# A change to a kernel

A Trainium2 kernel in raw Bass. Each change is traced through the code before it is run; then its result is given, and at the end why.

## The inputs

From the reference program:

~~~python
kernel_name = 'mk_recurrent_d1_jaxref_r8_073b31'
_drawn_inputs = setup_inputs
def setup_inputs(seed: int=0):
    np.random.seed(seed)
    _w = jnp.asarray
    def _L0_attn_setup():
        import jax, jax.numpy as jnp
        import numpy as np
        D_MODEL = 256
        NHEAD = 16
        LN_EPS = 1e-05
        key = jax.random.key(seed)
        ks = jax.random.split(key, 6)
        scale = 1.0 / np.sqrt(D_MODEL)
        return {'x': jax.random.normal(ks[0], (4, 512, D_MODEL), dtype=jnp.float32), 'Wq': jax.random.normal(ks[1], (D_MODEL, D_MODEL), dtype=jnp.float32) * scale, 'Wv': jax.random.normal(ks[2], (D_MODEL, D_MODEL), dtype=jnp.float32) * scale, 'Wg': jax.random.normal(ks[3], (D_MODEL, D_MODEL), dtype=jnp.float32) * scale, 'Wo': jax.random.normal(ks[4], (D_MODEL, D_MODEL), dtype=jnp.float32) * scale, 'beta': jnp.full((NHEAD,), -0.2, dtype=jnp.float32), 'ln_g': jnp.ones((D_MODEL,), dtype=jnp.float32), 'ln_b': jnp.zeros((D_MODEL,), dtype=jnp.float32)}
    _L0_attn_in = _L0_attn_setup()
    def _L0_ffn_setup():
        import jax, jax.numpy as jnp
        import numpy as np
        NUM_EXPERTS = 8
        TOP_K = 2
        key = jax.random.key(seed)
        ks = jax.random.split(key, 5)
        B, L, D, H = (2, 256, 256, 512)
        return {'layer_input': jax.random.normal(ks[0], (B, L, D), jnp.float32), 'router_weight': jax.random.normal(ks[1], (NUM_EXPERTS, D), jnp.float32) * 0.02, 'w_in': jax.random.normal(ks[2], (NUM_EXPERTS, 2 * H, D), jnp.float32) * 0.02, 'w_out': jax.random.normal(ks[3], (NUM_EXPERTS, D, H), jnp.float32) * 0.02, 'bias': jax.random.normal(ks[4], (D,), jnp.float32) * 0.02}
    _L0_ffn_in = _L0_ffn_setup()
    _d = {'L0_attn_x': _L0_attn_in['x'], 'L0_attn_Wq': _L0_attn_in['Wq'], 'L0_attn_Wv': _L0_attn_in['Wv'], 'L0_attn_Wg': _L0_attn_in['Wg'], 'L0_attn_Wo': _L0_attn_in['Wo'], 'L0_attn_beta': _L0_attn_in['beta'], 'L0_attn_ln_g': _L0_attn_in['ln_g'], 'L0_attn_ln_b': _L0_attn_in['ln_b'], 'L0_ffn_router_weight': _L0_ffn_in['router_weight'], 'L0_ffn_w_in': _L0_ffn_in['w_in'], 'L0_ffn_w_out': _L0_ffn_in['w_out'], 'L0_ffn_bias': _L0_ffn_in['bias']}
    _x0 = _d['L0_attn_x']
    _d['L0_attn_x'] = jax.random.normal(jax.random.fold_in(jax.random.key(seed), 1), (8, 512, 256), dtype=_x0.dtype)
    del _x0
    return _d
def setup_inputs(seed=0):
    import zlib
    import numpy as np
    out = dict(_drawn_inputs(seed))
    spreads = {'L0_attn_beta': (-0.20000000298023224, 0.6),
     'L0_attn_ln_g': (1.0, 0.6),
     'L0_attn_ln_b': (0.0, 0.8)}
    factors = {'L0_attn_Wq': 6.976,
     'L0_attn_Wv': 6.883,
     'L0_attn_Wg': 7.312,
     'L0_attn_Wo': 6.877,
     'L0_ffn_router_weight': 8.0,
     'L0_ffn_w_in': 8.0,
     'L0_ffn_w_out': 8.0,
     'L0_ffn_bias': 37.82}
    for name, (base, spread) in spreads.items():
        noise = np.random.default_rng([zlib.crc32(name.encode()), seed]).standard_normal(out[name].shape)
        drawn = base * np.exp(spread * noise) if base else spread * noise
        out[name] = jnp.asarray(drawn.astype(out[name].dtype))
    for name, factor in factors.items():
        out[name] = (out[name] * factor).astype(out[name].dtype)
    return out
~~~

## The kernel

This version passes the check below. Parts that the changes do not touch are left out, as marked.

~~~python
from contextlib import ExitStack
import numpy as np
import concourse.bass as bass
from concourse import mybir
F32, F16, I32 = mybir.dt.float32, mybir.dt.float16, mybir.dt.int32
ALU, ACT, AX = mybir.AluOpType, mybir.ActivationFunctionType, mybir.AxisListType
P = 128
B, S, D = 8, 512, 256
T = B * S
NT = T // P
KD = D // P
TPC = S // P
CH = B
NH = 16
E, HID, TOPK = 8, 512, 2
KH = HID // P
BLOCK = 256
SB = BLOCK // P
PAIRS = TOPK * T // BLOCK
SINGLES = E - 1
BLOCKS = PAIRS + SINGLES
UNIT_ROWS = P
LIST = PAIRS + E
REGION = T + BLOCK
SLOTS = E * REGION + BLOCK
META = 4
ROW = D + META
EW = KD * 2 * HID + KH * D
W_CHUNKS = CH - 2
PIECES = 4
PIECE = E * EW // (W_CHUNKS * PIECES)
STAGES = 4
X_EARLY = 7
AHEAD = 4
GROUPS = 2
GT = NT // GROUPS
GC = CH // GROUPS
WSCALE = 16.0
EPS = 1e-5
MASKED = -3.0e38
ROWS_OUT = T + P
N_SCATTERS = TOPK * NT
SCATTERS_FIRST = 14
SCATTERS_EACH = 8
POOL_ADDS = (1, 3, 5)
def repeat(eng, peeled, end, stride, body):
    for i in range(0, peeled, stride):
        body(i)
    with eng.Fori(peeled, end - stride + 1, stride) as i:
        body(i)
def units(b):
    return SB if not isinstance(b, int) or b < PAIRS else 1
def units_before(b, i):
    if not isinstance(b, int):
        return b if i == 0 else b - 1
    return sum(units(a) for a in range(i, b, 2))
def units_upto(b, i):
    if not isinstance(b, int):
        return b + 2 if i == 0 else b + 1
    return sum(units(a) for a in range(i, b + 1, 2))
def scatters_other(b, i):
    if not isinstance(b, int):
        return b if i == 0 else b + 1
    return sum(units(a) for a in range(1 - i, b, 2))
def build(nc, x, wq, wv, wg, wo, beta, ln_g, ln_b, router, w_exp, bias, out):
    ctx = ExitStack()
    with ctx:
        def sb(name, shape, dt=F32):
            return ctx.enter_context(nc.sbuf_tensor(name, shape, dt))
        def sem(name):
            return ctx.enter_context(nc.semaphore(name))
        slots_dram = nc.dram_tensor("slots_dram", (SLOTS, ROW), F32).ap()
        y_dram = nc.dram_tensor("y_dram", (ROWS_OUT, D), F32).ap()
# ... lines 74 to 82 left out
        WORK = 5 * KD * S + STAGES * PIECE
        work = sb("work", [P, WORK])
        at = [0]
        def part(raw, words):
            at[0] += words
            return raw[:, at[0] - words:at[0]]
        def recurrence_buffers(raw):
            n = KD * S
            return (part(raw, n).rearrange("p (m n) -> p m n", m=KD),
                    part(raw, n).rearrange("p (m n) -> p m n", m=KD),
                    part(raw, n // 2).bitcast(F16).rearrange("p (m n) -> p m n", m=KD),
                    part(raw, n // 2).bitcast(F16).rearrange("p (m n) -> p m n", m=KD))
# ... lines 95 to 102 left out
        slot_in = [part(rows_raw, SB * D).rearrange("p (s d) -> p s d", d=D) for _ in range(2)]
        split16 = [part(rows_raw, SB * D).bitcast(F16).rearrange("p (s h d) -> p s h d", s=SB, h=2)
                   for _ in range(2)]
# ... lines 106 to 114 left out
        ys = [part(rows_raw, SB * D).rearrange("p (s d) -> p s d", d=D) for _ in range(2)]
# ... lines 116 to 126 left out
        def x_of(c):
            return (x_early[:, c * TPC:(c + 1) * TPC, :] if c < X_EARLY else
                    x_late[:, (c - X_EARLY) * TPC:(c - X_EARLY + 1) * TPC, :])
        at[0] = (E - 3) * EW // 2
        def routing(shape, dims, dt=F32, words=None):
            a = part(w_raw, (words or int(np.prod(shape))))
            a = a.bitcast(dt) if dt is not F32 else a
            return a.rearrange(f"p ({' '.join(dims)}) -> p {' '.join(dims)}", **dict(zip(dims, shape)))
# ... lines 135 to 173 left out
        bankA, bankB, bankC, bankD = [
            ctx.enter_context(nc.psum_tensor(f"bank{n}", [P, 2, 512], F32)) for n in "ABCD"]
        AB = [bankA, bankB]
# ... lines 177 to 179 left out
        def silu_ps(c):
            return (bankA, bankB, bankC, bankD)[c % 4]
        def gt_ps(i):
            return AB[i][:, 0, :].rearrange("p (m n) -> p m n", m=KH)
        def flat(a):
            return a.rearrange("p m n -> p (m n)")
# ... lines 186 to 198 left out
        blocks_ready, rows_scattered, pads_filled = map(
            sem, ("blocks_ready", "rows_scattered", "pads_filled"))
# ... lines 201 to 204 left out
        w_ready, gate_ready, p_ready, p_hi_ready, p_lo_ready, s_ready = map(
            sem, ("w_ready", "gate_ready", "p_ready", "p_hi_ready", "p_lo_ready", "s_ready"))
# ... lines 207 to 210 left out
        slot_hi_ready, slot_lo_ready, h_ps, y_ps, y_sb = map(
            sem, ("slot_hi_ready", "slot_lo_ready", "h_ps", "y_ps", "y_sb"))
# ... lines 213 to 229 left out
        def _(sp):
            def load_x(g):
                for i in range(2):
                    if not isinstance(g, int) or g >= 2:
                        sp.wait_ge(x_loaded[i], g * 8)
                    sp.dma_start(xst[:, bass.ds(g * TPC + i * TPC, TPC), :],
                                 x_v[:, bass.ds(g * TPC + i * TPC, TPC), :]).then_inc(x_loaded[i], 16)
            repeat(sp, 2, CH, 2, load_x)
            def load_w(c):
                for i in range(PIECES):
                    if not isinstance(c, int) or c * PIECES + i >= STAGES:
                        sp.wait_ge(w_lo_ready, c * PIECES + (i + 1 - STAGES))
                    sp.dma_start(wst[:, i % STAGES, :], w_exp_v[:, bass.ds(c * PIECES + i, 1), :].rearrange(
                        "p a w -> p (a w)")).then_inc(wst_loaded[i % STAGES], 16)
# ... lines 244 to 259 left out
            sp.wait_ge(pads_filled, 16 * (E + 1))
            sp.wait_ge(rows_scattered, 16 * N_SCATTERS)
            def load_slots(b, i):
                row = sp.value_load(blk_row[0:1, bass.ds(b, 1)], min_val=0, max_val=E * REGION // P)
                sp.dma_start(slot_in[i][:, 0:units(b), :], slots_v[:, bass.ds(row, units(b)), 0:D])\
                  .then_inc(slot_loaded[i], 16)
            def load_meta(b, i):
                if not isinstance(b, int) or b >= 2:
                    sp.wait_ge(meta_ready, b - 1)
                row = sp.value_load(blk_row[0:1, bass.ds(b, 1)], min_val=0, max_val=E * REGION // P)
                sp.dma_start(meta_in[i], slots_v[:, bass.ds(row, SB), D:ROW]).then_inc(meta_loaded[i], 16)
            def transpose_slots(b, i):
                sp.wait_ge(slot_lo_ready, b + 1)
                if isinstance(b, int) and b >= PAIRS + 2:
                    sp.wait_ge(one_h_ps, b - PAIRS - 1)
                elif not isinstance(b, int) or b >= 2:
                    sp.wait_ge(h_ps, b * 2 - 2)
                if not isinstance(b, int) or 2 <= b < BLOCKS - 2:
                    load_slots(b + 2, i)
                for s in range(units(b)):
                    sp.dma_start_transpose(xT[i][:, :, s * P:s * P + P],
                                           split16[i][:, s, :, :].rearrange("p h d -> p (h d)"))\
                      .then_inc(xt_loaded[i], 16)
# ... lines 283 to 290 left out
            def next_slots(b, i):
                transpose_slots(b, i)
                if not isinstance(b, int) or 3 <= b < PAIRS + 1:
                    load_meta(b - 1, 1 - i)
# ... lines 295 to 330 left out
        def _(pool):
            n = [0]
            def step(ins):
                n[0] += 1
                ins.then_inc(pool_step, 1)
                pool.wait_ge(pool_step, n[0])
# ... lines 337 to 350 left out
            def rstd(i, var_ready, count, out_ready):
                pool.wait_ge(var_ready, count)
                if out_ready is x_rstd:
                    pool.tensor_scalar(stat[i][:, 2, :], mv[i][:, :, 0], -1.0, None, ALU.mult)
                    step(pool.tensor_scalar(stat[i][:, 0, :], mv[i][:, :, 1], EPS, None, ALU.add))
                step(pool.tensor_tensor(stat[i][:, 1, :], stat[i][:, 0, :], neg_half[:, :], ALU.pow))
                pool.tensor_tensor(stat[i][:, 2, :], stat[i][:, 2, :], stat[i][:, 1, :],
                                   ALU.mult).then_inc(out_ready, 1)
# ... lines 359 to 364 left out
            for a, pairs, odds in ((pair_of, (0, [[1, PAIRS]]), (PAIRS, [[1, E // 2], [0, 2]])),
                                   (odd_of, (SINGLES, [[1, PAIRS]]), (0, [[1, E]])),
                                   (unit_of, (0, [[SB, PAIRS]]), (SB * PAIRS, [[1, E]]))):
                for part_of, (first, pattern) in ((a[:, 0:PAIRS], pairs), (a[:, PAIRS:LIST], odds)):
                    pool.iota(part_of, pattern, base=first, channel_multiplier=0,
                              allow_small_or_imprecise_dtypes=True)
            step(pool.memset(n_pair[:, E:E + 1], 0.0))
            pool.iota(region[:, :], [[REGION, E]], base=0, channel_multiplier=0,
                      allow_small_or_imprecise_dtypes=True)
            step(pool.memset(seg[:, :, :], 1.0))
            step(pool.memset(seg[:, :, 0:1], 0.0))
# ... lines 376 to 380 left out
            scatters = [(pos_i[k][:, t:t + 1], rows[:, t, :]) for t in range(NT) for k in range(TOPK)]
            def scatter(first, end):
                for a in range(first, end):
                    slot, row = scatters[a]
                    if a % (TOPK * GT) == 0:
                        pool.wait_ge(routed, a // (TOPK * GT) + 1)
                    pool.indirect_dma_start(
                        out=slots_dram, out_offset=bass.IndirectOffsetOnAxis(slot, 0),
                        in_=row, in_offset=None,
                        bounds_check=SLOTS - 1, oob_is_err=False).then_inc(rows_scattered, 16)
            done = SCATTERS_FIRST
            scatter(0, done)
            for c in range(CH):
                if c >= 1:
                    pool.wait_ge(z_ready, c)
                rstd(0, y_var, c + 1, y_rstd)
                end = min(done + SCATTERS_EACH, N_SCATTERS)
                scatter(done, end)
                done = end
            n_meta = n[0]
            def meta(b, i, first):
                pool.wait_ge(meta_loaded[i], b * 8 + 16 if i == 0 else b * 8 + 8)
                if not first:
                    pool.wait_ge(y_sb, b - 1)
                e_b = blk_e[:, bass.ds(b, 1)].to_broadcast([P, SB])
                pool.tensor_tensor(is_first[i][:, :], meta_in[i][:, :, 0], e_b, ALU.subtract)\
                    .then_inc(pool_step, 1)
                pool.wait_ge(pool_step, b * 3 + n_meta + 1)
# ... lines 409 to 417 left out
            def meta_ones():
                pool.wait_ge(one_meta_loaded, 16 * SINGLES)
                before = n_meta + 3 * PAIRS
                pool.tensor_tensor(one_first, one_in[:, :, 0], blk_e[:, PAIRS:BLOCKS], ALU.subtract)\
                    .then_inc(pool_step, 1)
                pool.wait_ge(pool_step, before + 1)
                pool.tensor_scalar(one_first, one_first, 0.0, None, ALU.is_equal).then_inc(pool_step, 1)
                pool.wait_ge(pool_step, before + 2)
                pool.tensor_tensor(one_gate, one_in[:, :, 1], one_first, ALU.mult).then_inc(pool_step, 1)
                pool.wait_ge(pool_step, before + 3)
                pool.tensor_tensor(one_gate, one_gate, one_in[:, :, 2], ALU.add)
                pool.tensor_copy(one_dest, one_in[:, :, 3]).then_inc(one_meta_ready, 1)
            def scatter_y(b, i, first=False):
                ones = isinstance(b, int) and b >= PAIRS
                pool.wait_ge(y_sb, b + 1)
# ... lines 433 to 444 left out
                for s in range(units(b)):
                    to = one_dest[:, b - PAIRS:b - PAIRS + 1] if ones else dest[i][:, s:s + 1]
                    pool.indirect_dma_start(
                        out=y_dram, out_offset=bass.IndirectOffsetOnAxis(to, 0),
                        in_=ys[i][:, s, :], in_offset=None, bounds_check=ROWS_OUT - 1,
                        oob_is_err=True, compute_op=ALU.add).then_inc(y_scattered[i], 16)
            pool.wait_ge(rows_scattered, 16 * N_SCATTERS)
            meta(0, 0, True)
            meta(1, 1, True)
# ... lines 454 to 469 left out
        def _(act):
# ... lines 471 to 480 left out
            def norm_x(g):
                i = g % AHEAD
                act.wait_ge(x_rstd, g + 1)
                for j in range(g * TPC, (g + 1) * TPC):
                    last = act.activation(rows[:, j, 0:D], xst[:, j, :], ACT.Identity,
                                          bias=stat[i][:, 2, j % TPC:j % TPC + 1],
                                          scale=stat[i][:, 1, j % TPC:j % TPC + 1])
                last.then_inc(x_norm, 1)
            def high_xt(g, i):
                act.wait_ge(xt_ps, g + 1)
                act.activation(xnT[:, g, 0:KD, :], AB[i][:, :, :], ACT.Copy).then_inc(xt_hi_ready, 1)
            def route_gates(g):
                tiles = slice(g * GT, (g + 1) * GT)
                act.wait_ge(tops_ready, g + 1)
                act.activation(th[:, tiles], th[:, tiles], ACT.Tanh, scale=0.5 / WSCALE).then_inc(th_ready, 1)
# ... lines 496 to 509 left out
            def affine(c, buffers=early_buffers):
                _, w, _, _ = buffers
                act.wait_ge(zt_ps, c)
                if not isinstance(c, int) or c >= 2:
                    act.wait_ge(p_lo_ready, KD * (c - 1))
                for m in range(KD):
                    act.activation(w[:, m, :], bankD[:, m, :], ACT.Identity, bias=cols[:, 2, m:m + 1],
                                   scale=cols[:, 1, m:m + 1]).then_inc(w_ready, 1)
            def split_p(c, buffers=early_buffers):
                _, w, p_hi, _ = buffers
                if not isinstance(c, int) or c >= 2:
                    act.wait_ge(o_ps, c - 1)
                for m in range(KD):
                    act.wait_ge(p_ready, KD * (c - 1) + m + 1)
                    act.activation(p_hi[:, m, :], w[:, m, :], ACT.Copy).then_inc(p_hi_ready, 1)
            def convert_w(c, i):
                act.wait_ge(wst_loaded[i % STAGES], c * (PIECES // STAGES * 16) + (i // STAGES * 16 + 16))
                act.activation(w_hi[:, bass.ds((c * PIECES + i) * PIECE, PIECE)], wst[:, i % STAGES, :],
                               ACT.Copy, scale=WSCALE).then_inc(w_hi_ready, 1)
            def keep_s(c):
                act.wait_ge(o_ps, c)
                act.activation(s_all[:, bass.ds(c * TPC - TPC, TPC), :].rearrange("p t d -> p (t d)"),
                               bankC[:, :, :].rearrange("p a b -> p (a b)"), ACT.Copy,
                               scale=1.0 / WSCALE).then_inc(s_ready, 1)
            def recur(c, convert=True, last=False):
                later = not isinstance(c, int) or c >= 1
                if later:
                    affine(c)
                    split_p(c)
                act.wait_ge(g_ps, c + 1)
                if later:
                    act.wait_ge(p_ready, KD * c)
                act.activation(gate, bankC[:, :, :], ACT.Silu, scale=1.0 / WSCALE).then_inc(gate_ready, 1)
                for i in range(PIECES if convert else 0):
                    convert_w(c, i)
                if last:
                    act.wait_ge(rows_scattered, 16 * N_SCATTERS)
                    high_slots(0, 0)
                    high_slots(1, 1)
                act.wait_ge(y_rstd, c + 1)
                if later:
                    act.wait_ge(zt_ps, c)
                for j in range(TPC):
                    last = act.activation(z[:, j, :], bankD[:, j // 2, j % 2 * D:j % 2 * D + D],
                                          ACT.Identity, bias=stat[0][:, 2, j:j + 1],
                                          scale=stat[0][:, 1, j:j + 1])
                last.then_inc(z_ready, 1)
                if later:
                    keep_s(c)
            def high_slots(b, i):
                act.wait_ge(slot_loaded[i], b * 8 + 16 if i == 0 else b * 8 + 8)
                if not isinstance(b, int) or b >= 2:
                    act.wait_ge(xt_loaded[i], 16 * units_before(b, i))
                act.activation(split16[i][:, 0:units(b), 0, :], slot_in[i][:, 0:units(b), :], ACT.Copy)\
                   .then_inc(slot_hi_ready, 1)
            def half(b, i, j, before):
                n = units(b) * P
                act.wait_ge(h_ps, b * 2 + j + 1)
                if before >= 1:
                    act.wait_ge(g_ready, b * 2 - 1 + j)
                act.activation(sil[j][:, :, 0:n], AB[j][:, :, 0:n], ACT.Silu,
                               scale=1.0 / WSCALE).then_inc(sil_ready, 1)
                act.wait_ge(g_ready, b * 2 + j + 1)
                if before >= 2:
                    act.wait_ge(y_ps, b - 1)
                act.activation(g_hi[i][:, 2 * j:2 * j + 2, 0:n], g32[j][:, :, 0:n], ACT.Copy)\
                   .then_inc(g_hi_ready, 1)
            def halves(b, i, before):
                half(b, i, 0, before)
                if not isinstance(b, int) or b + 2 < BLOCKS:
                    high_slots(b + 2, i)
                half(b, i, 1, before)
            repeat(act, 1, W_CHUNKS, 1, recur)
            recur(CH - 2, convert=False)
            recur(CH - 1, convert=False, last=True)
            half(0, 0, 0, 0)
            affine(CH)
            half(0, 0, 1, 0)
            split_p(CH)
            high_slots(2, 0)
            half(1, 1, 0, 1)
            keep_s(CH)
            high_slots(3, 1)
            half(1, 1, 1, 1)
            with act.Fori(2, PAIRS - 3, 2) as b:
                halves(b, 0, 2)
                halves(b + 1, 1, 2)
            for b in range(PAIRS - 2, PAIRS):
                halves(b, b % 2, 2)
            for n in range(SINGLES):
                b, i = PAIRS + n, (PAIRS + n) % 2
                act.wait_ge(one_h_ps, n + 1)
                if n < 2:
# ... lines 603 to 606 left out
                if n < SINGLES - 2:
                    high_slots(b + 2, i)
                act.wait_ge(one_gt_ps, n + 1)
                act.wait_ge(y_ps, b - 1)
# ... lines 611 to 619 left out
        def _(dve):
            n = [0]
            def step(ins):
                n[0] += 1
                ins.then_inc(route_step, 1)
                dve.wait_ge(route_step, n[0])
# ... lines 626 to 639 left out
            def low_xt(g, i):
                dve.wait_ge(xt_hi_ready, g + 1)
                dve.tensor_tensor(xnT[:, g, KD:2 * KD, :], AB[i][:, :, :], xnT[:, g, 0:KD, :],
                                  ALU.subtract).then_inc(xt_lo_ready, 1)
            dve.wait_ge(consts, 2)
            stats_x(0)
            dve.wait_ge(rt_hi, 1)
            dve.scalar_tensor_tensor(rt[:, :, 1, :], rt_st[:, :, :], WSCALE, rt[:, :, 0, :],
                                     ALU.mult, ALU.subtract).then_inc(rt_split, 1)
            for g in range(1, AHEAD - 1):
                stats_x(g)
# ... lines 651 to 655 left out
                def by_token(a):
                    return a[:, tiles].unsqueeze(2).to_broadcast([P, GT, E])
# ... lines 658 to 675 left out
            def count(g):
                run_g, slot_g = run[:, g, :, :], slot_of[:, g, :, :]
                flat = "p e t -> p (e t)"
                dve.wait_ge(ranks_done, g + 1)
                step(dve.tensor_tensor_scan(run_g.rearrange(flat), seg[:, :, :].rearrange(flat),
                                            total_ps[:, g, :, :].rearrange(flat), 0.0, ALU.mult, ALU.add))
                step(dve.tensor_tensor(slot_g, run_g, rank_ps[:, g, :, :], ALU.add))
# ... lines 683 to 701 left out
            for g in range(CH):
# ... lines 703 to 705 left out
                if g == GC:
                    choose(0)
                    dve.wait_ge(wat_hi_ready, 1)
                    dve.scalar_tensor_tensor(wat_lo[:, :, :, :], wat_st, WSCALE, wat_hi[:, :, :, :],
                                             ALU.mult, ALU.subtract).then_inc(wat_lo_ready, 1)
                if g == GC + 1:
                    count(0)
# ... lines 713 to 728 left out
            def list_blocks():
                rows_e = float(REGION // P)
                by_block = [P, LIST, E]
                def each_block(a):
                    return a.unsqueeze(1).to_broadcast(by_block)
                def each_expert(a):
                    return a.unsqueeze(2).to_broadcast(by_block)
# ... lines 736 to 756 left out
                step(dve.scalar_tensor_tensor(blk_row_f[:, :], n_pair[:, 0:1].to_broadcast([P, LIST]), 2.0,
                                              blk_s[:, :], ALU.mult, ALU.add))
                dve.tensor_tensor(pair_row[:, :], pair_row[:, :], blk_row_f[:, :], ALU.subtract)
                step(dve.tensor_tensor(pair_e[:, :], pair_e[:, :], blk_e8[:, :], ALU.subtract))
                dve.tensor_tensor(pair_row[:, :], pair_row[:, :], is_pair[:, :], ALU.mult)
                step(dve.tensor_tensor(pair_e[:, :], pair_e[:, :], is_pair[:, :], ALU.mult))
                dve.tensor_tensor(blk_row_f[:, :], blk_row_f[:, :], pair_row[:, :], ALU.add)
                step(dve.tensor_tensor(blk_e8[:, :], blk_e8[:, :], pair_e[:, :], ALU.add))
                dve.tensor_single_scalar(blk_row[:, :], blk_row_f[0:1, 0:BLOCKS], float(E * REGION // P),
                                         ALU.min)
                step(dve.tensor_single_scalar(blk_e8[:, :], blk_e8[:, :], float(E - 1), ALU.min))
                dve.tensor_single_scalar(blk_off[:, :], blk_e8[0:1, 0:BLOCKS], float(EW), ALU.mult)
                dve.tensor_single_scalar(blk_e[:, :], blk_e8[:, 0:BLOCKS], -16.0, ALU.add)
                dve.tensor_tensor(pad_row[:, :], region[0:1, :], n_e[0:1, :], ALU.add)\
                   .then_inc(blocks_ready, 1)
            dve.wait_ge(lam_ready, 1)
            def recur(c, convert=True):
                states, _, _, _ = early_buffers
                later = not isinstance(c, int) or c >= 1
                dve.wait_ge(v_ps, c + 1)
                if later:
                    dve.wait_ge(yt_ps, c)
                for m in range(KD):
                    last = dve.tensor_tensor_scan(states[:, m, :], cols[:, 3, m:m + 1].to_broadcast([P, S]),
                                                  bankA[:, m, :], 0.0, ALU.mult, ALU.add)
                last.then_inc(states_ready, 1)
                if not later:
                    count(1)
                    count_blocks()
                for i in range(PIECES if convert else 0):
                    dve.wait_ge(w_hi_ready, (c - 1) * PIECES + (i + 1))
                    piece = bass.ds(((c - 1) * PIECES + i) * PIECE, PIECE)
                    dve.scalar_tensor_tensor(w_lo[:, piece], wst[:, i % STAGES, :], WSCALE, w_hi[:, piece],
                                             ALU.mult, ALU.subtract).then_inc(w_lo_ready, 1)
                dve.wait_ge(q_ps, c + 1)
                dve.wait_ge(states_ready, c + 1)
                dve.scalar_tensor_tensor(states, bankB[:, :, :], 1.0 / WSCALE ** 2, states,
                                         ALU.mult, ALU.mult).then_inc(prod_ready, 1)
                if later:
                    times_gate(c)
                    low_p(c)
                else:
                    place(1)
                dve.wait_ge(yt_ps, c + 1)
                if later:
                    dve.wait_ge(y_var, c)
                else:
                    dve.wait_ge(x_var, CH)
                for j in range(TPC):
                    last = dve.bn_stats(bn[0][:, j, :], bankD[:, j // 2, j % 2 * D:j % 2 * D + D])
                last.then_inc(ybn_done, 1)
                dve.wait_ge(ybn_done, c + 1)
                if later:
                    dve.wait_ge(y_rstd, c)
                dve.memset(spare[:, 4:5], 0.0)
                for j in range(TPC):
                    last = dve.bn_aggr(mv[0][:, j, :], bn[0][:, j, :])
                last.then_inc(yaggr_done, 1)
                dve.wait_ge(yaggr_done, c + 1)
                dve.wait_ge(z_ready, c) if later else dve.wait_ge(x_norm, CH)
                dve.tensor_scalar(stat[0][:, 2, :], mv[0][:, :, 0], -1.0, None, ALU.mult)
                dve.tensor_scalar(stat[0][:, 0, :], mv[0][:, :, 1], EPS, None, ALU.add).then_inc(y_var, 1)
                if isinstance(c, int) and c == 1:
                    list_blocks()
            def times_gate(c):
                _, w, _, _ = early_buffers
                for m in range(KD):
                    dve.wait_ge(w_ready, KD * (c - 1) + m + 1)
                    if m == 0:
                        dve.wait_ge(gate_ready, c)
                    dve.tensor_tensor(w[:, m, :], w[:, m, :], gate[:, m, :], ALU.mult).then_inc(p_ready, 1)
            def low_p(c):
                _, w, p_hi, p_lo = early_buffers
                for m in range(KD):
                    dve.wait_ge(p_hi_ready, KD * (c - 1) + m + 1)
                    dve.tensor_tensor(p_lo[:, m, :], w[:, m, :], p_hi[:, m, :], ALU.subtract)\
                       .then_inc(p_lo_ready, 1)
            recur(0, False)
            recur(1)
            with dve.Fori(2, W_CHUNKS + 1, 1) as c:
                recur(c)
            recur(CH - 1, False)
            dve.wait_ge(rows_scattered, 16 * N_SCATTERS)
            def low_slots(b, i):
                dve.wait_ge(slot_hi_ready, b + 1)
                dve.tensor_tensor(split16[i][:, 0:units(b), 1, :], slot_in[i][:, 0:units(b), :],
                                  split16[i][:, 0:units(b), 0, :], ALU.subtract).then_inc(slot_lo_ready, 1)
            def half(b, i, j):
                n = units(b) * P
                dve.wait_ge(sil_ready, b * 2 + j + 1)
                dve.scalar_tensor_tensor(g32[j][:, :, 0:n], sil[j][:, :, 0:n], 1.0 / WSCALE,
                                         AB[j][:, :, BLOCK:BLOCK + n],
                                         ALU.mult, ALU.mult).then_inc(g_ready, 1)
                dve.wait_ge(g_hi_ready, b * 2 + j + 1)
                dve.tensor_tensor(g_lo[i][:, 2 * j:2 * j + 2, 0:n], g32[j][:, :, 0:n],
                                  g_hi[i][:, 2 * j:2 * j + 2, 0:n], ALU.subtract).then_inc(g_split, 1)
            def gate_y(b, i, first):
                dve.wait_ge(y_ps, b + 1)
                ones = isinstance(b, int) and b >= PAIRS
                if ones:
                    dve.wait_ge(one_meta_ready, 1)
                else:
                    dve.wait_ge(meta_ready, b + 1)
                if not first:
                    dve.wait_ge(y_scattered[i], 16 * units_before(b, i))
                gates = one_gate[:, b - PAIRS:b - PAIRS + 1] if ones else gate_c[i]
                for s in range(units(b)):
                    last = dve.tensor_scalar(ys[i][:, s, :], bankC[:, i, s * D:s * D + D],
                                             gates[:, s:s + 1], None, ALU.mult)
                last.then_inc(y_sb, 1)
            def halves(b, i):
                half(b, i, 0)
                if not isinstance(b, int) or b + 2 < BLOCKS:
                    low_slots(b + 2, i)
                half(b, i, 1)
            low_slots(0, 0)
            low_slots(1, 1)
            half(0, 0, 0)
            times_gate(CH)
            half(0, 0, 1)
            low_p(CH)
            low_slots(2, 0)
            halves(1, 1)
            gate_y(0, 0, True)
            with dve.Fori(2, PAIRS - 3, 2) as b:
                halves(b, 0)
                gate_y(b - 1, 1, False)
                halves(b + 1, 1)
                gate_y(b, 0, False)
            for b in range(PAIRS - 2, PAIRS):
                halves(b, b % 2)
                gate_y(b - 1, (b - 1) % 2, False)
            for n in range(SINGLES):
                b, i = PAIRS + n, (PAIRS + n) % 2
# ... lines 891 to 895 left out
                if n < SINGLES - 2:
                    low_slots(b + 2, i)
                gate_y(b - 1, 1 - i, False)
                dve.wait_ge(one_g_hi, n + 1)
                dve.tensor_tensor(g_lo[i][:, :, 0:P], gt_ps(i), g_hi[i][:, :, 0:P], ALU.subtract)\
                   .then_inc(one_split, 1)
            gate_y(BLOCKS - 1, (BLOCKS - 1) % 2, False)
            def finish(c):
                dve.wait_ge(moe_silu, c + 1)
                dve.wait_ge(s_ready, CH)
                s_c = flat(s_all[:, c * TPC:(c + 1) * TPC, :])
                if c in POOL_ADDS:
                    dve.tensor_tensor(flat(res[c]), flat(silu_ps(c)), s_c, ALU.mult).then_inc(gated, 1)
                else:
                    dve.tensor_tensor(flat(silu_ps(c)), flat(silu_ps(c)), s_c, ALU.mult).then_inc(gated, 1)
            def add_x(c):
                dve.wait_ge(gated, c + 1)
                dve.wait_ge(x_early_loaded, 16 * X_EARLY)
                dve.wait_ge(x_late_loaded, 16)
                dve.tensor_tensor(flat(res[c]), flat(silu_ps(c)), flat(x_of(c)), ALU.add).then_inc(dve_added, 1)
# ... lines 916 to 921 left out
        def _(pe):
            def three(out_ap, pairs, hi_l, lo_l, hi_r, lo_r):
                todo = [(a(k), b(k)) for k in pairs for a, b in ((hi_l, hi_r), (hi_l, lo_r), (lo_l, hi_r))]
                for n, (lhsT, rhs) in enumerate(todo):
                    last = pe.matmul(out_ap, lhsT, rhs, start=(n == 0), stop=(n == len(todo) - 1))
                return last
            pe.wait_ge(consts, 2)
            def transpose_x(g, i):
                pe.wait_ge(x_norm, g + 1)
                if g >= 2:
                    pe.wait_ge(xt_lo_ready, g - 1)
                for j in range(TPC):
                    for k in range(KD):
                        last = pe.transpose(AB[i][:, k, j * P:j * P + P],
                                            rows[:, g * TPC + j, k * P:k * P + P], ident32[:, :])
                last.then_inc(xt_ps, 1)
            def route_x(g):
                pe.wait_ge(xt_lo_ready, g + 1)
                for j in range(TPC):
                    for q in range(2 * KD):
                        last = pe.matmul(logits_ps[:, g * TPC + j, :, :].rearrange("p h e -> p (h e)"),
                                         xnT[:, g, q, j * P:j * P + P],
                                         rt[:, q % KD, :, :].rearrange("p h e -> p (h e)"),
                                         start=(q == 0), stop=(q == 2 * KD - 1))
                return last
            def count_ranks(g):
                pe.wait_ge(chosen_ready, g + 1)
                chosen_g = chosen[:, g, :, :].rearrange("p e t -> p (e t)")
                pe.matmul(rank_ps[:, g, :, :].rearrange("p e t -> p (e t)"), not_before[:, :], chosen_g,
                          start=True, stop=True)
                pe.matmul(total_ps[:, g, :, :].rearrange("p e t -> p (e t)"), ones16[:, :], chosen_g,
                          start=True, stop=True).then_inc(ranks_done, 1)
            def project_half(bank, a, c, m):
                return three(bank[:, m, :], range(KD),
                             lambda k: wat_hi[:, a, k, m * P:m * P + P],
                             lambda k: wat_lo[:, a, k, m * P:m * P + P],
                             lambda k: xnT[:, bass.ds(c, 1), k, :].rearrange("p a n -> p (a n)"),
                             lambda k: xnT[:, bass.ds(c, 1), KD + k, :].rearrange("p a n -> p (a n)"))
            def project(bank, a, c):
                project_half(bank, a, c, 0)
                return project_half(bank, a, c, 1)
# ... lines 963 to 972 left out
            transpose_x(CH - 1, 1)
            project_half(bankC, 2, 0, 1).then_inc(g_ps, 1)
            for g in range(CH - 3, CH):
                route_x(g).then_inc(logits_done, 1)
            def transpose_z(c):
                pe.wait_ge(z_ready, c)
                for j in range(TPC):
                    for m in range(KD):
                        last = pe.transpose(bankD[:, m, j * P:j * P + P], z[:, j, m * P:m * P + P],
                                            ident32[:, :])
                last.then_inc(zt_ps, 1)
            def project_out(c):
                _, _, p_hi, p_lo = early_buffers
                pe.wait_ge(p_lo_ready, KD * c)
                for j in range(TPC):
                    last = three(bankC[:, j // 2, j % 2 * D:j % 2 * D + D], range(KD),
                                 lambda k: p_hi[:, k, j:S:TPC],
                                 lambda k: p_lo[:, k, j:S:TPC],
                                 lambda k: wat_hi[:, 3, k, :],
                                 lambda k: wat_lo[:, 3, k, :])
                last.then_inc(o_ps, 1)
            def recur(c, last=False):
                states, _, _, _ = early_buffers
                later = not isinstance(c, int) or c >= 1
                if later:
                    pe.wait_ge(prod_ready, c)
                project(bankB, 0, c).then_inc(q_ps, 1)
                if later:
                    transpose_z(c)
                if not isinstance(c, int) or c >= 2:
                    pe.wait_ge(s_ready, c - 1)
                if later:
                    project(bankC, 2, c).then_inc(g_ps, 1)
                pe.wait_ge(prod_ready, c + 1)
                if later:
                    pe.wait_ge(w_ready, KD * c)
                for j in range(TPC):
                    for m in range(KD):
                        y_t = pe.transpose(bankD[:, j // 2, j % 2 * D + m * P:j % 2 * D + m * P + P],
                                            states[:, m, j * P:j * P + P], ident32[:, :])
                y_t.then_inc(yt_ps, 1)
                if not last:
                    pe.wait_ge(states_ready, c + 1)
                    project(bankA, 1, c + 1).then_inc(v_ps, 1)
                if later:
                    pe.wait_ge(gate_ready, c + 1)
                    project_out(c)
            project(bankA, 1, 0).then_inc(v_ps, 1)
            count_ranks(1)
            repeat(pe, 1, CH - 1, 1, recur)
            recur(CH - 1, last=True)
            def weights_at(b):
                return pe.value_load(blk_off[0:1, bass.ds(b, 1)], min_val=0, max_val=(E - 1) * EW)
            def slots_here(b, i):
                pe.wait_ge(xt_loaded[i], 16 * units_upto(b, i))
            def hidden(b, i, j, off, first):
                if not first:
                    pe.wait_ge(g_ready, b * 2 - 1 + j)
                for m in (2 * j, 2 * j + 1):
                    for half in range(2):
                        col = half * HID + m * P
                        last = three(AB[j][:, m % 2, half * BLOCK:half * BLOCK + units(b) * P], range(KD),
                                     lambda k: w_hi[:, bass.ds(off + (k * 2 * HID + col), P)],
                                     lambda k: w_lo[:, bass.ds(off + (k * 2 * HID + col), P)],
                                     lambda k: xT[i][:, k, 0:units(b) * P],
                                     lambda k: xT[i][:, KD + k, 0:units(b) * P])
                last.then_inc(h_ps, 1)
            def outputs(b, i, off, first):
                if isinstance(b, int) and b >= PAIRS:
                    pe.wait_ge(one_split, b - PAIRS + 1)
                else:
                    pe.wait_ge(g_split, b * 2 + 2)
                if first:
                    pe.wait_ge(s_ready, CH)
                else:
                    pe.wait_ge(y_sb, b - 1)
                for s in range(units(b)):
                    last = three(bankC[:, i, s * D:s * D + D], range(KH),
                                 lambda k: g_hi[i][:, k, s * P:s * P + P],
                                 lambda k: g_lo[i][:, k, s * P:s * P + P],
                                 lambda k: w_hi[:, bass.ds(off + (KD * 2 * HID + k * D), D)],
                                 lambda k: w_lo[:, bass.ds(off + (KD * 2 * HID + k * D), D)])
                last.then_inc(y_ps, 1)
            def one_block(b, i):
                off = weights_at(b)
                slots_here(b, i)
                hidden(b, i, 0, off, False)
                hidden(b, i, 1, off, False)
                outputs(b - 1, 1 - i, weights_at(b - 1), False)
            def first_blocks():
                pe.wait_ge(w_lo_ready, W_CHUNKS * PIECES)
                off = weights_at(0)
                slots_here(0, 0)
                hidden(0, 0, 0, off, True)
                transpose_z(CH)
                hidden(0, 0, 1, off, True)
                off = weights_at(1)
                slots_here(1, 1)
                hidden(1, 1, 0, off, False)
                project_out(CH)
                hidden(1, 1, 1, off, False)
                outputs(0, 0, weights_at(0), True)
            first_blocks()
            with pe.Fori(2, PAIRS - 3, 2) as b:
                one_block(b, 0)
                one_block(b + 1, 1)
            for b in range(PAIRS - 2, PAIRS):
                one_block(b, b % 2)
            def row_hidden(n, i, off):
                if n < 2:
                    pe.wait_ge(g_ready, 2 * PAIRS - 1 + n)
                else:
                    pe.wait_ge(one_split, n - 1)
                for half in range(2):
                    last = three(AB[i][:, half, :], range(KD),
                                 lambda k: xT[i][:, k, 0:P],
                                 lambda k: xT[i][:, KD + k, 0:P],
                                 lambda k: w_hi[:, bass.ds(off + (k * 2 * HID + half * HID), HID)],
                                 lambda k: w_lo[:, bass.ds(off + (k * 2 * HID + half * HID), HID)])
                last.then_inc(one_h_ps, 1)
            def transpose_g(n, i):
                pe.wait_ge(one_g, n + 1)
                for k in range(KH):
                    last = pe.transpose(gt_ps(i)[:, k, :], flat(g32[i])[:, k * P:k * P + P], ident32[:, :])
                last.then_inc(one_gt_ps, 1)
            off_before, off = weights_at(PAIRS - 1), weights_at(PAIRS)
            for n in range(SINGLES):
                b, i = PAIRS + n, (PAIRS + n) % 2
# ... lines 1101 to 1108 left out
_OUT_SHAPE = (B, S, D)
def kernel(L0_attn_x, L0_attn_Wq, L0_attn_Wv, L0_attn_Wg, L0_attn_Wo, L0_attn_beta, L0_attn_ln_g,
# ... lines 1111 to 1113 left out
    def by_partition(a):
        return np.ascontiguousarray(a.reshape(KD, P, -1).transpose(1, 0, 2))
    def column(a):
        return np.ascontiguousarray(a.reshape(KD, P).T)
# ... lines 1118 to 1132 left out
    args = [nc.dram_tensor(k, v.shape, mybir.dt.from_np(v.dtype), kind="ExternalInput").ap()
            for k, v in arrays.items()]
    out = nc.dram_tensor("out", (T, D), F32, kind="ExternalOutput").ap()
# ... lines 1136 to 1139 left out
~~~

## The check

Each version is built for the chip and then run in the instruction-level simulator with its race detector on. The run must end, and the outputs must be finite and agree with the reference within bounds. A version can fail by a data race, a semaphore race, a deadlock, NaN or inf, wrong values, a read of memory that it has not written, or a refusal by the build. The simulator fills memory that was never written with NaN and refuses most reads of bytes that still belong to an earlier tile. The race detector takes semaphore waits and drains, with what follows from them, as order. Queue order serves between TensorE's matmuls and transposes, except in the row-tile case below; on another engine it does not order a compute instruction's write after an earlier compute instruction's read, whatever the distance. It also counts as data races, when nothing orders them, two engines on one PSUM bank and 32-partition quadrant, reads included; two matmuls from different row tiles of one tiling mode into one bank and quadrant; and two Pool instructions in which different Q7 cores both read or both write the same 16 partitions, the cores being counted from each operand's start partition. A wait on an engine's compute instruction covers its earlier compute instructions. Most reads of SBUF or PSUM bytes last written under another tensor's name are refused, padding included.

## Change 1, to the kernel above

~~~diff
--- before.py
+++ after.py
@@ -41,7 +41,7 @@
 ROWS_OUT = T + P
 N_SCATTERS = TOPK * NT
 SCATTERS_FIRST = 14
-SCATTERS_EACH = 8
+SCATTERS_IN = (9, 9, 8, 8, 8, 8, 0, 0)
 POOL_ADDS = (1, 3, 5)
 def repeat(eng, peeled, end, stride, body):
     for i in range(0, peeled, stride):
@@ -394,7 +394,7 @@
                 if c >= 1:
                     pool.wait_ge(z_ready, c)
                 rstd(0, y_var, c + 1, y_rstd)
-                end = min(done + SCATTERS_EACH, N_SCATTERS)
+                end = done + SCATTERS_IN[c]
                 scatter(done, end)
                 done = end
             n_meta = n[0]
@@ -533,6 +533,10 @@
                                scale=1.0 / WSCALE).then_inc(s_ready, 1)
             def recur(c, convert=True, last=False):
                 later = not isinstance(c, int) or c >= 1
+                if last:
+                    act.wait_ge(rows_scattered, 16 * N_SCATTERS)
+                    high_slots(0, 0)
+                    high_slots(1, 1)
                 if later:
                     affine(c)
                     split_p(c)
@@ -542,10 +546,6 @@
                 act.activation(gate, bankC[:, :, :], ACT.Silu, scale=1.0 / WSCALE).then_inc(gate_ready, 1)
                 for i in range(PIECES if convert else 0):
                     convert_w(c, i)
-                if last:
-                    act.wait_ge(rows_scattered, 16 * N_SCATTERS)
-                    high_slots(0, 0)
-                    high_slots(1, 1)
                 act.wait_ge(y_rstd, c + 1)
                 if later:
                     act.wait_ge(zt_ps, c)
@@ -583,14 +583,14 @@
             recur(CH - 2, convert=False)
             recur(CH - 1, convert=False, last=True)
             half(0, 0, 0, 0)
+            half(0, 0, 1, 0)
             affine(CH)
-            half(0, 0, 1, 0)
             split_p(CH)
             high_slots(2, 0)
             half(1, 1, 0, 1)
+            half(1, 1, 1, 1)
+            high_slots(3, 1)
             keep_s(CH)
-            high_slots(3, 1)
-            half(1, 1, 1, 1)
             with act.Fori(2, PAIRS - 3, 2) as b:
                 halves(b, 0, 2)
                 halves(b + 1, 1, 2)
@@ -770,7 +770,7 @@
                 dve.tensor_tensor(pad_row[:, :], region[0:1, :], n_e[0:1, :], ALU.add)\
                    .then_inc(blocks_ready, 1)
             dve.wait_ge(lam_ready, 1)
-            def recur(c, convert=True):
+            def recur(c, convert=True, last=False):
                 states, _, _, _ = early_buffers
                 later = not isinstance(c, int) or c >= 1
                 dve.wait_ge(v_ps, c + 1)
@@ -792,6 +792,10 @@
                 dve.wait_ge(states_ready, c + 1)
                 dve.scalar_tensor_tensor(states, bankB[:, :, :], 1.0 / WSCALE ** 2, states,
                                          ALU.mult, ALU.mult).then_inc(prod_ready, 1)
+                if last:
+                    dve.wait_ge(rows_scattered, 16 * N_SCATTERS)
+                    low_slots(0, 0)
+                    low_slots(1, 1)
                 if later:
                     times_gate(c)
                     low_p(c)
@@ -831,16 +835,15 @@
                     dve.wait_ge(p_hi_ready, KD * (c - 1) + m + 1)
                     dve.tensor_tensor(p_lo[:, m, :], w[:, m, :], p_hi[:, m, :], ALU.subtract)\
                        .then_inc(p_lo_ready, 1)
+            def low_slots(b, i):
+                dve.wait_ge(slot_hi_ready, b + 1)
+                dve.tensor_tensor(split16[i][:, 0:units(b), 1, :], slot_in[i][:, 0:units(b), :],
+                                  split16[i][:, 0:units(b), 0, :], ALU.subtract).then_inc(slot_lo_ready, 1)
             recur(0, False)
             recur(1)
             with dve.Fori(2, W_CHUNKS + 1, 1) as c:
                 recur(c)
-            recur(CH - 1, False)
-            dve.wait_ge(rows_scattered, 16 * N_SCATTERS)
-            def low_slots(b, i):
-                dve.wait_ge(slot_hi_ready, b + 1)
-                dve.tensor_tensor(split16[i][:, 0:units(b), 1, :], slot_in[i][:, 0:units(b), :],
-                                  split16[i][:, 0:units(b), 0, :], ALU.subtract).then_inc(slot_lo_ready, 1)
+            recur(CH - 1, False, last=True)
             def half(b, i, j):
                 n = units(b) * P
                 dve.wait_ge(sil_ready, b * 2 + j + 1)
@@ -861,7 +864,7 @@
                     dve.wait_ge(y_scattered[i], 16 * units_before(b, i))
                 gates = one_gate[:, b - PAIRS:b - PAIRS + 1] if ones else gate_c[i]
                 for s in range(units(b)):
-                    last = dve.tensor_scalar(ys[i][:, s, :], bankC[:, i, s * D:s * D + D],
+                    last = dve.tensor_scalar(ys[i][:, s, :], bankD[:, i, s * D:s * D + D],
                                              gates[:, s:s + 1], None, ALU.mult)
                 last.then_inc(y_sb, 1)
             def halves(b, i):
@@ -869,14 +872,14 @@
                 if not isinstance(b, int) or b + 2 < BLOCKS:
                     low_slots(b + 2, i)
                 half(b, i, 1)
-            low_slots(0, 0)
-            low_slots(1, 1)
             half(0, 0, 0)
+            half(0, 0, 1)
             times_gate(CH)
-            half(0, 0, 1)
             low_p(CH)
             low_slots(2, 0)
-            halves(1, 1)
+            half(1, 1, 0)
+            half(1, 1, 1)
+            low_slots(3, 1)
             gate_y(0, 0, True)
             with dve.Fori(2, PAIRS - 3, 2) as b:
                 halves(b, 0)
@@ -1043,11 +1046,11 @@
                 else:
                     pe.wait_ge(g_split, b * 2 + 2)
                 if first:
-                    pe.wait_ge(s_ready, CH)
+                    pe.wait_ge(w_ready, KD * CH)
                 else:
                     pe.wait_ge(y_sb, b - 1)
                 for s in range(units(b)):
-                    last = three(bankC[:, i, s * D:s * D + D], range(KH),
+                    last = three(bankD[:, i, s * D:s * D + D], range(KH),
                                  lambda k: g_hi[i][:, k, s * P:s * P + P],
                                  lambda k: g_lo[i][:, k, s * P:s * P + P],
                                  lambda k: w_hi[:, bass.ds(off + (KD * 2 * HID + k * D), D)],
@@ -1064,14 +1067,14 @@
                 off = weights_at(0)
                 slots_here(0, 0)
                 hidden(0, 0, 0, off, True)
+                hidden(0, 0, 1, off, True)
                 transpose_z(CH)
-                hidden(0, 0, 1, off, True)
                 off = weights_at(1)
                 slots_here(1, 1)
                 hidden(1, 1, 0, off, False)
-                project_out(CH)
                 hidden(1, 1, 1, off, False)
                 outputs(0, 0, weights_at(0), True)
+                project_out(CH)
             first_blocks()
             with pe.Fori(2, PAIRS - 3, 2) as b:
                 one_block(b, 0)
~~~

### Trace

1. Hunks in order.
- Constants: `SCATTERS_EACH` becomes `SCATTERS_IN = (9, 9, 8, 8, 8, 8, 0, 0)`.
- Pool loop: `end = done + SCATTERS_IN[c]`; touches `rows_scattered` and `slots_dram`.
- ACT `recur`: the block of the wait on `rows_scattered` and `high_slots` 0 and 1 moves to the top.
- ACT tail: `half(0,0,1)` goes before `affine(CH)`, and `half(1,1,1)` before `high_slots(3, 1)` and `keep_s(CH)`.
- DVE `recur`: new parameter `last=False`; after `prod_ready`, `if last:` waits on `rows_scattered` and runs `low_slots` 0 and 1.
- DVE: `low_slots` is defined earlier; the final call is `recur(CH - 1, False, last=True)`; the standalone wait and the two calls go away.
- DVE `gate_y` reads bankD instead of bankC; the order of the first blocks changes.
- PE `outputs`: bankD instead of bankC, and the first wait becomes `w_ready, KD * CH`; `transpose_z(CH)` and `project_out(CH)` move later.

2. Scatter counts. `N_SCATTERS` = 2 * 32 = 64. `done` starts at 14, then 23, 32, 40, 48, 56, 64, 64, 64. The sum reaches 64 exactly. The wait `routed` >= 2 is issued at a = 32, which is in trip c = 2. Before the change the trips gave 22, 30, 38, so a = 32 was also in trip c = 2. `routed` itself is raised in code that is partly left out; `place(1)` is called in DVE `recur(0)`. The counts agree.

3. ACT `recur` with `last` at the top. Is the flag still the parameter there? The block now stands before `last = act.activation(z[:, j, :], ...)`, so the name holds the argument. For c = 0..6 it is False and for c = 7 True. At c = 7 `high_slots(0, 0)` waits for `slot_loaded[0]` >= 16 and `high_slots(1, 1)` for `slot_loaded[1]` >= 16. All scatters are issued by Pool trip 5, which needs `z_ready` 5 and `y_var` 6. Both come from trips before 7, if DVE gets that far. ACT alone raises no fault here.

4. DVE `recur`, the same question: what does `last` hold at the new `if last:`? The body in order is:
`for m in range(KD): last = dve.tensor_tensor_scan(states[:, m, :], ...)`
`last.then_inc(states_ready, 1)`
then, in trip 0, `count(1)` and `count_blocks()`, then the product with `.then_inc(prod_ready, 1)`, then `if last:`.
The parameter is a local name, and the scan loop has rebound it to the instruction object before the test. That object has a `then_inc` method, so it is not None. An ordinary Python object is true unless its class says otherwise. So the test is true in every call, whatever was passed.

5. Trip c = 0, `recur(0, False)`. The name `low_slots` is defined above this call, so tracing raises no name error. DVE gets, right after the product, `dve.wait_ge(rows_scattered, 16 * N_SCATTERS)`, that is `rows_scattered` >= 1024. Can this be met while DVE stands there? Pool issues `scatter(0, 14)`, which gives at most 14 * 16 = 224. Then trip c = 0 calls `rstd(0, y_var, 1, y_rstd)`, whose first line is `pool.wait_ge(var_ready, count)`, so `y_var` >= 1.

6. Who increments `y_var`? The printed increment is DVE's `dve.tensor_scalar(stat[0][:, 0, :], ...).then_inc(y_var, 1)`, at the end of `recur(0)`, behind the new wait. Pool issues scatter 14 only after that `rstd`. So DVE waits for 1024 with 224 available, and Pool waits for `y_var` 1 with 0. This is a cycle that no timing opens. `place(1)` also stands behind the wait in the `else` branch, and the second half of the scatters waits on `routed` 2.

7. Does another wait on DVE hang earlier? `low_slots(0, 0)` would wait on `slot_hi_ready` >= 1, which ACT raises only in trip 7; that is a second cycle behind the first. Before the new wait, DVE trip 0 needs `v_ps` 1, `ranks_done` 2 through `count(1)`, `q_ps` 1 and `states_ready` 1. PE issues `project(bankA, 1, 0)`, `count_ranks(1)` and `project(bankB, 0, 0)` without any product. So DVE does reach the wait. `count_blocks` is left out.

8. The remaining places, briefly. PE `outputs(0)` writes bankD after `w_ready` 16. Eight calls of `affine` with two increments each give 16, and the last reads bankD, so the reader is finished. `gate_y(0)` reads bankD index 0 after `y_ps` 1. `outputs(1)` writes index 1, a different 2 KiB bank, and `outputs(2)` waits for `y_sb` 1, which closes the reuse of index 0. The Trainium skill's PSUM page tells an author to guard by bank and quadrant, and the waits do that.

9. `project_out(CH)` writes bankC after `p_lo_ready` 16. That follows `p_hi_ready` 16 from `split_p(CH)`, which ACT issues after `keep_s(7)`, so the bank's last reader is covered. `keep_s(CH)` waits for `o_ps` 8.

10. Does `half(0,0,1)` before `times_gate(CH)` overwrite live data? The places of `sil` and `g32` are left out, so this stays unsettled. It cannot be reached before step 6.

11. Could the build refuse first? The extra `low_slots` calls use the same operands and fp16 SBUF output as the late ones, on every trip and inside the Fori body, so no new operand form arises. No build error follows from printed lines.

12. Weighing: the shadowed `last` puts the wait for 1024 into DVE trip 0, with Pool stuck at 224, on every schedule. No racing access before it was found. The forecast is a hang.

Verdict before the run: it deadlocks (chance of passing: 3 in 100).

### Result

The version deadlocked.

~~~text
DeadlockException: Deadlock detected!
simulate(): machine quiescent with 27 timeline(s) still parked — deadlock:
  core 0 I-105: parked on SemWait { wait: SyncWait { sync_type: semaphore, id: 155, ant_name: Some("w_lo_ready"), wait_mode: sem_ge_imm, wait_value: Some(1), wait_reg: None }, receive_overhead_ns: 0 }
  core 0 I-1216: parked on SemWait { wait: SyncWait { sync_type: semaphore, id: 145, ant_name: Some("y_var"), wait_mode: sem_ge_imm, wait_value: Some(1), wait_reg: None }, receive_overhead_ns: 35 }
  core 0 I-1695: parked on SemWait { wait: SyncWait { sync_type: semaphore, id: 146, ant_name: Some("y_rstd"), wait_mode: sem_ge_imm, wait_value: Some(1), wait_reg: None }, receive_overhead_ns: 8 }
  core 0 I-2272: parked on SemWait { wait: SyncWait { sync_type: semaphore, id: 133, ant_name: Some("rows_scattered"), wait_mode: sem_ge_imm, wait_value: Some(1024), wait_reg: None }, receive_overhead_ns: 11 }
  core 0 I-3131: parked on SemWait { wait: SyncWait { sync_type: semaphore, id: 147, ant_name: Some("z_ready"), wait_mode: sem_ge_reg, wait_value: None, wait_reg: Some("PE_PE_repeat_fori_3088_i_snap_3091") }, receive_overhead_ns: 29 }
[cut]
~~~

## Trying a fix

Steps 4 to 6 found it: the scan loop rebinds `last`, so DVE trip 0 parks at `rows_scattered` 1024 (I-2272). Pool's wait for `y_var` 1 (I-1216) and ACT's for `y_rstd` 1 (I-1695) follow. The parameter must survive until `if last:`.

~~~diff
--- before.py
+++ after.py
@@ -778,7 +778,7 @@
                     dve.wait_ge(yt_ps, c)
                 for m in range(KD):
-                    last = dve.tensor_tensor_scan(states[:, m, :], cols[:, 3, m:m + 1].to_broadcast([P, S]),
+                    scan = dve.tensor_tensor_scan(states[:, m, :], cols[:, 3, m:m + 1].to_broadcast([P, S]),
                                                   bankA[:, m, :], 0.0, ALU.mult, ALU.add)
-                last.then_inc(states_ready, 1)
+                scan.then_inc(states_ready, 1)
                 if not later:
                     count(1)
~~~

With the scan under its own name, `if last:` holds only in trip 7. Pool issues scatter 64 in trip 5, and ACT raises `slot_hi_ready` before `affine(7)`, so the new DVE waits can be met. Later bindings of `last` follow the test. The remaining risk is a hidden overlap: `xT` may now be written before trip 7 ends, and its place and some SP waits are left out. The moved PSUM uses look guarded, so a pass is likely. Chance of passing: 87 in 100.

The patched version passed the check.

The run confirms the cause and the forecast; the overlap feared for `xT` raised nothing, and the patched version was not run on a chip. The patch cures the fault, adds no order and gives up no part of the change. DVE `recur` still binds `last` in its two later loops, and ACT `recur` in its `z` loop, all below their tests, so no printed place needs mending. No run tested the moved scatters or the bankD hunks alone.

## Why change 1 failed

The deciding rule comes from the code: a Python assignment in a body rebinds the parameter for every later test of that name, and two waits that form a cycle never open. Before the change DVE `recur` had no parameter `last`, and its wait on `rows_scattered` stood after the final call. A chip would hang too (not run): each engine blocks on its semaphore, and the Trainium skill's page on debugging hangs names an unsatisfiable set of waits as a cause.

The trace in hindsight. Step 4 decided it, by asking what `last` holds at the new test, and steps 5 and 6 closed the cycle; all three hold. Recounted: 14 + 9 + 9 + 8 + 8 + 8 + 8 = 64 by trip 5, a = 32 in trip 2, and eight `affine` calls times two = 16. Step 7's `count_blocks` was left out; the parked wait on 1024 shows DVE got past it. Step 10 left `sil` and `g32` open; the patched version keeps that order, and the check raised nothing there. Step 11's question about the build is settled: the program reached the simulator.

To carry over. When a flag parameter is added to a builder function, or its test is moved, check whether the body assigns the same name before the test. If it does, the test sees the assigned value: trace the guarded lines in every call that it now lets in or shuts out, from the first trip on.
